# A change to a kernel

A Trainium2 kernel in raw Bass. Each change is traced through the code before it is run; then its result is given, and at the end why.

## The inputs

From the reference program:

~~~python
kernel_name = 'mk_metaformer_d2_conv_nhwc512_r4_a82363'
~~~

The reference program's inputs, by name, type and shape:

~~~text
x: float32 [16, 16, 16, 128]
L0_conv_Wq: float32 [128, 64]
L0_conv_bq: float32 [64]
L0_conv_Wk: float32 [128, 64]
L0_conv_bk: float32 [64]
L0_conv_Wv: float32 [128, 64]
L0_conv_bv: float32 [64]
L0_conv_Wr: float32 [64, 128]
L0_conv_br: float32 [128]
L0_ffn_Wg: float32 [128, 8]
L0_ffn_W1: float32 [8, 128, 512]
L0_ffn_b1: float32 [8, 512]
L0_ffn_W2: float32 [8, 512, 128]
L0_ffn_b2: float32 [8, 128]
L1_conv_kernel: float32 [3, 3, 16, 128]
L1_conv_bias: float32 [128]
L1_ffn_W1: float32 [512, 128]
L1_ffn_b1: float32 [512]
L1_ffn_W2: float32 [512, 512]
L1_ffn_b2: float32 [512]
L1_ffn_W3: float32 [128, 512]
L1_ffn_b3: float32 [128]
~~~

## The kernel

This version passes the check below. Parts that the changes do not touch are left out, as marked.

~~~python
from contextlib import ExitStack
import concourse.bass as bass
from concourse import mybir
F32 = mybir.dt.float32
F16 = mybir.dt.float16
BF16 = mybir.dt.bfloat16
ACT = mybir.ActivationFunctionType
ALU = mybir.AluOpType
AX = mybir.AxisListType
B, HW, C = 16, 16, 128
NPOS = HW * HW
TOK = B * NPOS
TILE = 512
IPT = TILE // NPOS
NT = TOK // TILE
PAIRS = NT // 2
QT = TILE // 128
DIM = 64
NE, HID = 8, 512
MC = HID // 128
TAPS = 9
PAD = HW + 2
STEPS = NPOS - 1
DT = 1.0 / STEPS
SUM = 4 * B
FULL = 6 * B
SCALE_V = 2.0 ** 8
SCALE_Y = 2.0 ** 18
SCALE_U = 2.0 ** 16
COEF = (DT / 2, DT, DT / 6)
COEF_OF = (0, 0, 1, 2)
LN_CONV, LN_TOK = 1e-6, 1e-5
GROUPS = NT * NE
SPG = 2
# ... lines 35 to 43 stand in the diff
S_STAT = S_TAIL + 1
S_CONV = S_STAT + 2 * NT
S_OUT = S_CONV + 2 * B
CONV_START = 4
CONV_PER_SLOT = (2, 2, 3, 3, 2, 2, 3, 2, 2, 2, 2, 2)
OGB = 4
OG = B // OGB
S_PLAIN = S_OUT + OG
# ... lines 52 to 54 left out
def build(nc, scores, x, wkq, wv, wr, bkq, bv, br, wg, w1, b1, w2, b2, ck, cb, r1, r2, r3, r3n, rb1, rb2, rb3, ident,
          iota, sel_e, out):
    ctx = ExitStack()
    with ctx:
        def sb(name, shape, dt=F32):
            return ctx.enter_context(nc.sbuf_tensor(name, shape, dt))
        def sem(name):
            return ctx.enter_context(nc.semaphore(name))
        X = sb("X", [128, TOK])
        N = sb("N", [128, TOK])
        ONES = sb("ONES", [128, 128])
        ID = sb("ID", [128, 128])
        D4 = sb("D4", [128, 4, TILE])
        SQ4 = sb("SQ4", [128, 4, TILE])
# ... lines 69 to 75 left out
        KQ = D
        V = sb("V", [DIM, 2, TILE])
# ... lines 78 to 96 left out
        W1HL, W2HL = sb("W1HL", [128, 2 * NE * HID], F16), sb("W2HL", [128, 2 * NE * HID], F16)
# ... lines 98 to 100 left out
        B1 = sb("B1", [128, NE * MC])
        B2 = sb("B2", [128, NE])
        B1E, B2E = sb("B1E", [128, MC]), sb("B2E", [128, 1])
# ... lines 104 to 108 left out
        G16 = G[:, 0:2048].bitcast(F16).rearrange("p (h m n) -> p h m n", h=2, m=MC)
# ... lines 110 to 115 left out
        NHL = sb("NHL", [128, TOK])
        W1F = NHL[:, :]
        NH = NHL[:, 0:TOK // 2].bitcast(F16)
        NL = NHL[:, TOK // 2:TOK].bitcast(F16)
# ... lines 120 to 122 left out
        NPF, NPH, NPL = (a.rearrange("p (y x) -> p y x", y=PAD) for a in
                         (G[:, 0:PADDED], G[:, PADDED:3 * PADDED // 2].bitcast(F16),
                          G[:, 3 * PADDED // 2:2 * PADDED].bitcast(F16)))
        CKH, CKL = sb("CKH", [128, TAPS * 128], F16), sb("CKL", [128, TAPS * 128], F16)
        PNH, PNL = sb("PNH", [128, PT], F16), sb("PNL", [128, PT], F16)
# ... lines 128 to 130 left out
        PGH = SQ[:, 0, :].bitcast(F16)[:, 0:2 * MC * PT].rearrange("p (a n) -> p a n", a=2)
        PGL = SQ[:, 1, :].bitcast(F16)[:, 0:2 * MC * PT].rearrange("p (a n) -> p a n", a=2)
        PACC = SD[:, 0, :].rearrange("p (e n) -> p e n", e=NE)
        PMO = sb("PMO", [128, PT])
        RH2, RL2 = sb("RH2", [128, MC, MC, 128], F16), sb("RL2", [128, MC, MC, 128], F16)
        RH3, RL3 = sb("RH3", [128, MC, 128], F16), sb("RL3", [128, MC, 128], F16)
        RHU = sb("RHU", [128, 3, MC, MC, 128], F16)
        RLU = sb("RLU", [128, 3, MC, MC, 128], F16)
        IDU, IDV = sb("IDU", [128, 128], BF16), sb("IDV", [128, 128], BF16)
        RB1, RB2 = sb("RB1", [128, MC]), sb("RB2", [128, MC])
        RB3, RB3D = sb("RB3", [128, 1]), sb("RB3D", [128, 1])
        G0 = sb("G0", [128, MC])
        CW = sb("CW", [128, MC, B])
        CI = sb("CI", [128, 4, MC, 2, B], F16)
# ... lines 145 to 150 stand in the diff
        Y = sb("Y", [128, B])
        YB = sb("YB", [128, B])
        UNSCALE = sb("UNSCALE", [128, B])
        HA, HB = sb("HA", [128, MC, 2, B], F16), sb("HB", [128, MC, 2, B], F16)
        HSS = sb("HSS", [128, MC, 2, B], F16)
        XIN = N[:, :].rearrange("p (t q c) -> p t q c", t=NT, q=QT)
        YS = N[:, :].rearrange("p (b s) -> p b s", b=B)
# ... lines 158 to 164 stand in the diff
        x_tr, x_c = sem("x_tr"), sem("x_c")
        ln_mean, ln_dev, ln_sq, ln_var, ln_log, ln_sd, ln_out = (
            sem("ln_" + k) for k in ("mean", "dev", "sq", "var", "log", "sd", "out"))
        at_pk, at_pv, at_kq, at_v, at_mk, at_mv, at_exp = (sem("at_" + k) for k in ("pk", "pv", "kq", "v", "mk", "mv", "exp"))
        at_tr, at_tk, at_prod, at_rp, at_gd, at_gds = (sem("at_" + k) for k in ("tr", "tk", "prod", "rp", "gd", "gds"))
        at_o, at_ot, at_y, at_x = (sem("at_" + k) for k in ("o", "ot", "y", "x"))
        g_l, g_v, g_e, g_ss, g_st, g_stc, g_sc = (sem("g_" + k) for k in ("l", "v", "e", "ss", "st", "stc", "sc"))
        pm_n, pm_s, pm_h, pm_g, pm_hi, pm_lo, pm_w, pm_e, pm_x, pm_ln, cv_p = (
# ... lines 173 to 186 stand in the diff
            return bass.ts(2 * i + par, TILE)
        SMALL = [(WKQ[:, :], wkq), (WV[:, :], wv), (WR[:, :], wr), (BKQ[:, :], bkq),
                 (BV[:, :], bv), (BR[:, :], br), (WG[:, :], wg), (B1[:, :], b1), (B2[:, :], b2),
                 (CB[:, :], cb), (IOTA[:, :], iota), (SELE[:, :, :], sel_e)]
        ODE = [(RB1[:, :], rb1), (RB2[:, :], rb2), (RB3[:, :], rb3), (R1K[:, :], r1), (R2F, r2), (R3F, r3), (R3N, r3n)]
        flat_w, quarters = "p e m n -> p (e m n)", "p (q n) -> p q n"
        def quarter(q):
            parts = [(W1H.rearrange(flat_w), W1L.rearrange(flat_w), W1F, SCALE_M),
                     (W2H.rearrange(flat_w), W2L.rearrange(flat_w), W2F, SCALE_M),
                     (RH2[:].rearrange(flat_w), RL2[:].rearrange(flat_w), R2F, SCALE_V),
                     (RH3[:].rearrange("p m n -> p (m n)"), RL3[:].rearrange("p m n -> p (m n)"), R3F, DT / 6 * SCALE_Y),
                     (CKH[:, :], CKL[:, :], CK[:, :, :].rearrange("p t n -> p (t n)"), SCALE_C)]
            return [(*(a.rearrange(quarters, q=4)[:, bass.ds(q, 1)] for a in p[:3]), p[3]) for p in parts]
        def fused_quarter(q):
            return [(*(a[:, c, bass.ds(q, 1)].rearrange("p k m n -> p k (m n)") for a in (RHU, RLU)),
                     W13F[:, bass.ds(q, 1)], SCALE_U * COEF[c]) for c in range(3)]
# ... lines 203 to 209 left out
        def count(s, j, layer, h):
            return 16 * s + 4 * j + 2 * layer + h + 1
# ... lines 212 to 220 left out
        def moe_round(step, expert, i, late=True):
            def beside(slot):
                if late:
# ... lines 224 to 227 left out
        def moe_tail(step, expert):
            step(S_TAIL, False, lambda slot: expert(GROUPS - 1, slot + SLOTS))
        @block.sync
        def _(sp):
            sp.dma_start(ID[:, :], ident).then_inc(id_in, 16)
            for t in range(NT):
                sp.dma_start(XIN[:, t], x[t * TILE:(t + 1) * TILE, :].rearrange("(q p) c -> p q c", p=128)).then_inc(x_in[t], 16)
            for dst, src in SMALL:
                sp.dma_start(dst, src).then_inc(w_in, 16)
            for dst, src in ODE:
                sp.dma_start(dst, src).then_inc(rk_in, 16)
# ... lines 239 to 260 left out
        def _(gp):
            nc.gpsimd.memset(CK[:, :, :], 0.0).then_inc(ck_zero, 1)
            g = nc.gpsimd
            gp.wait_ge(rk_in, 16 * len(ODE))
            gp.wait_ge(mw_in, 32)
            gp.wait_ge(ck_in, 16 * 8)
            for q in range(4):
                for hi, _lo, src, scale in quarter(q):
                    t = g.tensor_scalar(hi, src, scale, None, ALU.mult)
# ... lines 270 to 281 stand in the diff
            def gelu_low(i, m):
                gp.wait_ge(mo_f, MC * i + m + 1)
                g.tensor_tensor(GL[:, m], GF[:, m % 2], GH[:, m], ALU.subtract).then_inc(mo_lo, 1)
            def add(i):
                gp.wait_ge(mo_y, PIECES * (i + 1))
                tok = bass.ts(i // NE if isinstance(i, int) else gp.snap(i // NE), TILE)
                g.tensor_tensor(X[:, tok], X[:, tok], TMP, ALU.add).then_inc(mo_x, 1)
# ... lines 289 to 314 stand in the diff
                g.tensor_tensor(X[:, tok], X[:, tok], TMPC, ALU.add).then_inc(cv_x, 1)
            gp.wait_ge(cv_x, B)
# ... lines 317 to 325 stand in the diff
        @block.tensor
        def _(pe):
            mm = nc.tensor.matmul
            def layer_norm(p, beside):
                def mean(t):
                    mm(PS[t][:, :], ONES[:, :], X[:, bass.ts(t, TILE)], start=True, stop=True).then_inc(ln_mean, 1)
                for t in range(NT // 2):
                    mean(t)
                for t in range(NT):
                    pe.wait_ge(ln_sq, NT * p + t + 1)
                    mm(PS[t][:, :], ONES[:, :], SQ4[:, t % 4], start=True, stop=True).then_inc(ln_var, 1)
# ... lines 337 to 341 left out
            for t in range(NT):
# ... lines 343 to 345 left out
                for q in range(QT):
                    tr = nc.tensor.transpose(PA[t % 2][:, bass.ts(q, 128)], XIN[:, t, q], ID[:, :])
# ... lines 348 to 350 left out
            def fuse(half):
                if half == 0:
                    pe.wait_ge(rk_in, 16 * len(ODE))
                    pe.wait_ge(ln_log, NT // 2)
                    for k in range(MC):
                        t = mm(PS[k][:, :], R3N[:, bass.ts(k, 128)], R1K[:, :], start=True, stop=True)
# ... lines 357 to 359 left out
            def project(i):
                for par in range(2):
                    mm(PS[4 + par][:, :], WKQ[:, :], N[:, tile(i, par)], start=True, stop=True).then_inc(at_pk, 1)
                for par in range(2):
                    mm(PS[6 + par][0:DIM, :], WV[:, :], N[:, tile(i, par)], start=True, stop=True).then_inc(at_pv, 1)
            def attention_round(i, nxt=True):
                for par in range(2):
                    pe.wait_ge(at_exp, 2 * i + par + 1)
                    for q in range(QT):
                        t = nc.tensor.transpose(PA[par][:, bass.ts(q, 128)], KQ[:, par, bass.ts(q, 128)], ID[:, :])
# ... lines 370 to 372 left out
                for par in range(2):
                    pe.wait_ge(at_tk, 2 * i + par + 1)
                    for b in range(IPT):
                        for h in range(2):
                            t = mm(PB[par][0:DIM, bass.ts(b, DIM)], TK[:, par, 2 * b + h, 0:DIM],
                                   TK[:, par, 2 * b + h, DIM:128], start=(h == 0), stop=(h == 1))
                    t.then_inc(at_gd, 1)
                for par in range(2):
                    pe.wait_ge(at_gds, 2 * i + par + 1)
                    for b in range(IPT):
                        t = mm(PA[par][:, bass.ts(b, NPOS)], GD[:, par, b], V[:, par, bass.ts(b, NPOS)],
                               start=True, stop=True)
                    t.then_inc(at_o, 1)
                for par in range(2):
                    pe.wait_ge(at_ot, 2 * i + par + 1)
                    mm(PB[par][:, :], WR[:, :], OT[:, par], start=True, stop=True).then_inc(at_y, 1)
# ... lines 389 to 395 left out
            def logits(half):
                if half == 0:
                    pe.wait_ge(w_lo, 4)
                    pe.wait_ge(ln_log, NT + NT // 2)
                    for m in range(MC):
                        t = mm(PS[1][:, m:m + 1], R1K[:, bass.ts(m, 128)], RB3[:, :], start=(m == 0), stop=(m == MC - 1))
                    t.then_inc(rk_g0, 1)
                for t in range(NT // 2 * half, NT // 2 * (half + 1)):
                    pe.wait_ge(ln_out, NT + t + 1)
                    for n in range(QT * t, QT * (t + 1)):
                        r = mm(PS[0][:, bass.ts(n, NE)], N[:, bass.ts(n, 128)], WG[:, :], start=True, stop=True)
# ... lines 407 to 409 left out
            def turn(half):
                for b in range(B):
                    t = nc.tensor.transpose(PS[4 + b // 4][0:NE, bass.ts(b % 4, 128)], GP[:, 2 * b + half], ID[:, :])
                    if b % 4 == 3:
                        t.then_inc(g_st, 1)
            pe.wait_ge(g_ss, 1)
            turn(0)
            pe.wait_ge(g_stc, 4)
            for e in range(NE):
                t = mm(PS[3][:, bass.ts(e, PT)], SELE[:, e], STC[:, :], start=True, stop=True)
# ... lines 420 to 422 left out
            def down(e):
                pe.wait_ge(pm_lo, e + 1)
                acc = PS[2][:, bass.ts(e, PT)]
                for m in range(MC):
                    c = bass.ts(m, PT)
                    mm(acc, W2H[:, e, m], PGH[:, e % 2, c], start=(m == 0), stop=False)
                    mm(acc, W2L[:, e, m], PGH[:, e % 2, c], start=False, stop=False)
                    t = mm(acc, W2H[:, e, m], PGL[:, e % 2, c], start=False, stop=(m == MC - 1))
                t.then_inc(pm_w, 1)
            for e in range(NE):
                if e >= 2:
                    pe.wait_ge(pm_g, e - 1)
                for m in range(MC):
                    h = PS[e % 2][:, bass.ts(m, PT)]
                    mm(h, W1H[:, e, m], PNH[:, :], start=True, stop=False)
                    mm(h, W1L[:, e, m], PNH[:, :], start=False, stop=False)
                    t = mm(h, W1H[:, e, m], PNL[:, :], start=False, stop=True)
# ... lines 440 to 446 left out
            mm(PA[0][:, 0:PT], ONES[:, :], XP[:, :], start=True, stop=True).then_inc(ln_mean, 1)
            pe.wait_ge(ln_sq, 2 * NT + 1)
            mm(PB[0][:, 0:PT], ONES[:, :], SQ[:, 0, 0:PT], start=True, stop=True).then_inc(ln_var, 1)
            pe.wait_ge(ck_in, 16 * 8)
            pe.wait_ge(pm_ln, 1)
            for n in range(SUB):
                y, x_ = n // 2, n % 2
                t = mm(PA[1][:, 0:B], CK[:, 3 * (y + 1) + x_ + 1], corners(PMO[:, :])[:, :, y, x_],
# ... lines 455 to 457 left out
            mm(PA[0][:, 0:B], ONES[:, :], X1[:, :], start=True, stop=True).then_inc(ln_mean, 1)
            pe.wait_ge(ln_sq, 2 * NT + 2)
            mm(PB[0][:, 0:B], ONES[:, :], SQ[:, 0, 0:B], start=True, stop=True).then_inc(ln_var, 1)
            pe.wait_ge(rk_y, 1)
            for m in range(MC):
                t = mm(PS[3][:, bass.ts(m, B)], R1K[:, bass.ts(m, 128)], Y[:, :], start=(m == 0), stop=(m == MC - 1))
            t.then_inc(rk_u0, 1)
            PP, PK = (PS[0:2], PS[2:4]), PS[4]
            W = 2 * 2 * B
# ... lines 467 to 473 stand in the diff
                        for k in ks:
                            mm(out[m // 2][:, 2 * B * (m % 2):2 * B * (m % 2) + B], lo[:, k, m], src[:, k, 0],
                               start=False, stop=False)
                def high(ks, ms, stop):
                    for m in ms:
                        for k in ks:
                            t = mm(out[m // 2][:, bass.ts(m % 2, 2 * B)], hi[:, k, m], src[:, k], start=False,
                                   stop=(stop and m % 2 == 1 and k == 3))
                    return t
                pe.wait_ge(rk_hi, count(s, j, lay, 0))
                low((0, 1), range(MC))
# ... lines 485 to 491 stand in the diff
                pe.wait_ge(rk_lo, count(s, j, lay, 1))
                high((2, 3), (0, 1), True).then_inc(rk_p, 1)
                high((1,), (3,), False)
# ... lines 495 to 506 stand in the diff
                    pe.wait_ge(mo_y, PIECES * g)
                for lay, m, k in PE_ORDER[slot] if slot < SLOTS else ():
                    if lay == 0:
                        if k == 0 and m >= 2:
                            pe.wait_ge(mo_f, MC * g + m - 1)
                        w = (W1L if k == 1 else W1H)
                        v = (NL if k == 2 else NH)[:, bass.ts(g // NE, TILE)]
# ... lines 514 to 523 left out
                    t = mm(out[:, :], w, v, start=start, stop=stop)
                    if k == 2 and lay == 0:
                        t.then_inc(mo_h, 1)
                    elif stop:
                        t.then_inc(mo_acc, 1)
            def keep_clock():
                mm(PS[7][:, :], CKH[:, 0:128], CKL[:, 0:TILE], start=True, stop=True)
            def statistics(t, slot):
                if 4 <= slot < 11 or slot == SLOTS - 1:
                    keep_clock()
                if slot < 4:
                    r = mm(PS[5][:, bass.ts(slot, 128)], ONES[:, :], X[:, bass.ds(t * TILE + 128 * slot, 128)],
# ... lines 536 to 539 left out
                if 0 <= q < 4:
                    if q == 0:
                        pe.wait_ge(st_sq, t + 1)
                    r = mm(PS[6][:, bass.ts(q, 128)], ONES[:, :], SQ[:, 0, bass.ts(q, 128)], start=True, stop=True)
                    if q == 3:
                        r.then_inc(st_var, 1)
            def conv(t, slot):
# ... lines 547 to 550 left out
                for n in range(begin, begin + CONV_PER_SLOT[c]) if c >= 0 else ():
# ... lines 552 to 557 left out
                    r = mm(PS[5][:, 0:NPOS], (CKL if k == 1 else CKH)[:, bass.ts(tap, 128)],
                           (NPL if k == 2 else NPH)[:, dy:dy + HW, dx:dx + HW], start=(n == 0), stop=(n == 3 * TAPS - 1))
                    if n == 3 * TAPS - 1:
                        r.then_inc(cv_p2, 1)
            def step(s, first, beside=lambda slot: None, r=0):
                for j in range(4):
# ... lines 564 to 588 stand in the diff
            pe.wait_ge(n_lo, 1)
            pe.wait_ge(g_sc, 8)
            step(0, True)
            moe_round(step, expert, -1, late=False)
            with pe.Fori(0, GROUPS - 1) as i:
                moe_round(step, expert, i)
# ... lines 595 to 600 left out
            with pe.Fori(0, B) as t:
                for r in range(2):
                    step(S_CONV + 2 * t + r, False, lambda slot, t=t: conv(t, slot), r)
            def give(i, slot):
                keep_clock()
                q = slot - 2
                if 0 <= q < OGB:
                    if q == 0:
                        pe.wait_ge(o_s, i + 1)
                    r = nc.tensor.transpose(PS[5][:, bass.ts(q, 128)], FIRST_SUM[:, q], ID[:, :])
                    if q == OGB - 1:
                        r.then_inc(o_tr, 1)
                if slot == 7:
                    pe.wait_ge(o_c, i + 1)
            with pe.Fori(0, OG) as i:
                step(S_OUT + i, False, lambda slot, i=i: give(i, slot))
# ... lines 617 to 624 stand in the diff
                    t = nc.tensor.transpose(PS[i][:, bass.ts(q, 128)], second_sum(i)[:, q], ID[:, :])
                t.then_inc(o_tr, 1)
        @block.scalar
        def _(act):
            A = nc.scalar.activation
            def layer_norm(p, eps):
# ... lines 631 to 701 left out
            for e in range(NE):
# ... lines 703 to 705 left out
                for m in range(MC):
                    c = bass.ts(m, PT)
                    t = A(PGF[:, e % 2, c], PS[e % 2][:, c], ACT.Gelu, bias=B1[:, MC * e + m:MC * e + m + 1], scale=1.0 / SCALE_M)
# ... lines 709 to 721 left out
            def expert(g, slot):
                first = isinstance(g, int) and g == 0
                if slot in ACT_ORDER:
                    m, full = ACT_ORDER[slot]
# ... lines 726 to 728 left out
                    else:
                        act.wait_ge(mo_h, MC * g + m + 1)
                        if m == 0:
                            act.wait_ge(b1e, g + 1)
                            if not first:
                                act.wait_ge(mo_acc, g)
                    A(GF[:, m % 2] if full else GH[:, m], PS[5 + m % 2][:, :], ACT.Gelu,
                      bias=B1E[:, m:m + 1], scale=1.0 / SCALE_M).then_inc(mo_f if full else mo_hi, 1)
            def statistics(t, slot):
                if slot == 10:
                    act.wait_ge(st_dev, t + 1)
                    A(SQ[:, 0], DD[:, bass.ts(t, TILE)], ACT.Square).then_inc(st_sq, 1)
                if slot == 14:
                    act.wait_ge(st_var, t + 1)
                    nc.scalar.copy(LV[:, bass.ts(t, TILE)], PS[6][:, :]).then_inc(cn_v, 1)
# ... lines 744 to 752 left out
            def step(s, first, beside=lambda slot: None, r=0):
                for j in range(4):
                    for lay, hi, scale in ((0, HA, SCALE_U), (1, HB, SCALE_V)):
                        for h in range(2):
                            act.wait_ge(rk_r, count(s, j, lay, h))
                            src, full = (PSUM[:, 2 * lay + h, c:c + 2 * B].rearrange("p (m b) -> p m b", m=2) for c in (SUM, FULL))
                            A(hi[:, 2 * h:2 * h + 2, 0], src, ACT.Tanh, scale=1.0 / scale).then_inc(rk_hi, 1)
                            A(full, src, ACT.Tanh, scale=1.0 / scale).then_inc(rk_f, 1)
                        beside(8 * r + 2 * j + lay)
            act.wait_ge(w_lo, 4)
            step(0, True)
            moe_round(step, expert, -1, late=False)
# ... lines 765 to 775 left out
            with act.Fori(0, B) as t:
                for r in range(2):
                    step(S_CONV + 2 * t + r, False, lambda slot, t=t: conv(t, slot), r)
# ... lines 779 to 782 left out
            with act.Fori(0, OG) as i:
                step(S_OUT + i, False, lambda slot, i=i: give(i, slot))
            with act.Fori(S_PLAIN, STEPS) as s:
# ... lines 786 to 790 left out
        def _(dve):
            v = nc.vector
            TT, TS, STT = v.tensor_tensor, v.tensor_scalar, v.scalar_tensor_tensor
            def layer_norm(p):
                for i in range(NT // 4):
                    for k in range(4):
                        dve.wait_ge(ln_mean, NT * p + 4 * i + k + 1)
                        TT(D4[:, k], X[:, bass.ts(4 * i + k, TILE)], PS[4 * i + k][:, :], ALU.subtract).then_inc(ln_dev, 1)
                    for k in range(4):
                        dve.wait_ge(ln_sd, NT * p + 4 * i + k + 1)
                        TT(N[:, bass.ts(4 * i + k, TILE)], D4[:, k], SQ4[:, k], ALU.mult).then_inc(ln_out, 1)
# ... lines 802 to 808 left out
            def maxima(i, which):
                src, done, at_m = ((KQ, at_kq, at_mk), (V, at_v, at_mv))[which]
                for par in range(2):
                    dve.wait_ge(done, 2 * i + par + 1)
                    v.tensor_reduce(NM[:, par, bass.ts(which, IPT)], src[0:DIM, par].rearrange("p (b n) -> p b n", b=IPT),
                                    AX.X, ALU.max, negate=True).then_inc(at_m, 1)
            def attention_round(i, nxt=True):
                if nxt:
                    maxima(i + 1, 0)
                for par in range(2):
                    dve.wait_ge(at_rp, 2 * i + par + 1)
                    dve.wait_ge(at_gd, 2 * i + par + 1)
                    for b in range(IPT):
                        t = TS(GD[:, par, b, 0:DIM], PB[par][0:DIM, bass.ts(b, DIM)], RP[:, par, b:b + 1], None, ALU.mult)
                    t.then_inc(at_gds, 1)
                for hi, lo, src, scale in fused_quarter(i):
                    t = TS(hi, src, scale, None, ALU.mult)
# ... lines 826 to 834 left out
            def residual(i):
                for par in range(2):
                    dve.wait_ge(at_y, 2 * i + par + 1)
                    STT(X[:, tile(i, par)], PB[par][:, :], BR[:, :], X[:, tile(i, par)], ALU.add, ALU.add).then_inc(at_x, 1)
            def low_halves(i):
                dve.wait_ge(w_hi, i + 1)
                for hi, lo, src, scale in quarter(i):
                    STT(lo, src, scale, hi, ALU.mult, ALU.subtract)
                dve.wait_ge(u_hi, i + 1)
                for hi, lo, src, scale in fused_quarter(i):
                    t = STT(lo, src, scale, hi, ALU.mult, ALU.subtract)
                t.then_inc(w_lo, 1)
            def reciprocals(i):
                for par in range(2):
                    dve.wait_ge(at_exp, 2 * i + par + 1)
                    TT(RP[:, par], SE[:, par, 0:IPT], SE[:, par, IPT:2 * IPT], ALU.mult).then_inc(at_prod, 1)
# ... lines 851 to 856 left out
            dve.wait_ge(w13_out, MC)
            with dve.Fori(0, PAIRS - 1) as i:
                attention_round(i)
            attention_round(PAIRS - 1, False)
            dve.wait_ge(at_x, NT)
# ... lines 862 to 884 stand in the diff
                ins.then_inc(g_v, 1)
                dve.wait_ge(g_v, links[0])
            ALL = [128, NT * QT, NE]
            def wide(k):
                return GR[:, k].unsqueeze(2).to_broadcast(ALL)
# ... lines 890 to 893 left out
            link(TT(GA[:, :, :], LOGITS, wide(0), ALU.subtract))
            dve.wait_ge(g_e, 1)
            link(v.tensor_reduce(GR[:, 1], GP[:, :, :], AX.X, ALU.add))
            link(v.reciprocal(GR[:, 1], GR[:, 1]))
            link(TT(GP[:, :, :], GP[:, :, :], wide(1), ALU.mult))
            link(v.tensor_reduce(GR[:, 2], GP[:, :, :], AX.X, ALU.max))
            link(TT(GA[:, :, :], GP[:, :, :], wide(2), ALU.is_lt))
            link(STT(GA[:, :, :], GA[:, :, :], float(NE), IO, ALU.mult, ALU.add))
            link(v.tensor_reduce(GR[:, 3], GA[:, :, :], AX.X, ALU.min))
            link(TT(GO[:, :, :], IO, wide(3), ALU.is_equal))
            link(STT(GQ[:, :, :], GO[:, :, :], -2.0, GP[:, :, :], ALU.mult, ALU.add))
            link(v.tensor_reduce(GR[:, 4], GQ[:, :, :], AX.X, ALU.max))
            link(TT(GA[:, :, :], GQ[:, :, :], wide(4), ALU.is_lt))
            link(STT(GA[:, :, :], GA[:, :, :], float(NE), IO, ALU.mult, ALU.add))
            link(v.tensor_reduce(GR[:, 5], GA[:, :, :], AX.X, ALU.min))
            link(TT(GQ[:, :, :], IO, wide(5), ALU.is_equal))
            link(TT(GO[:, :, :], GO[:, :, :], GQ[:, :, :], ALU.add))
            link(STT(GR[:, 6], GR[:, 2], 1e-6, GR[:, 4], ALU.add, ALU.add))
            link(v.reciprocal(GR[:, 6], GR[:, 6]))
            link(TS(GR[:, 6], GR[:, 6], 1.0 / SCALE_M, None, ALU.mult))
            link(TT(GP[:, :, :], GP[:, :, :], GO[:, :, :], ALU.mult))
            TT(GP[:, :, :], GP[:, :, :], wide(6), ALU.mult).then_inc(g_ss, 1)
# ... lines 916 to 921 stand in the diff
                    dve.wait_ge(pm_w, e - 1)
# ... lines 923 to 928 stand in the diff
            dve.wait_ge(pm_e, 1)
            dve.wait_ge(pm_s, 1)
            TT(PACC, PACC, PS[3][:, :].rearrange("p (e n) -> p e n", e=NE), ALU.mult).then_inc(pm_e, 1)
            dve.wait_ge(pm_e, 2)
            v.tensor_reduce(PMO[:, :], PACC.rearrange("p e n -> p n e"), AX.X, ALU.add).then_inc(pm_e, 1)
            dve.wait_ge(pm_e, 3)
            TT(corners(XP[:, :]), corner(X[:, :]), corners(PMO[:, :]), ALU.add).then_inc(pm_x, 1)
            for n, (width, src, out) in enumerate(((PT, XP, PMO), (B, X1, Y))):
                dve.wait_ge(ln_mean, 2 * NT + n + 1)
                dve.wait_ge(pm_x, n + 1)
                TT(D[:, 0, 0:width], src[:, :], PA[0][:, 0:width], ALU.subtract).then_inc(ln_dev, 1)
                dve.wait_ge(ln_sd, 2 * NT + n + 1)
                TT(out[:, :], D[:, 0, 0:width], SD[:, 0, 0:width], ALU.mult).then_inc(pm_ln if n == 0 else rk_y, 1)
                if n == 0:
                    dve.wait_ge(cv_p, 1)
                    STT(X1[:, :], PA[1][:, 0:B], CB[:, :], corners(XP[:, :])[:, :, 0, 0], ALU.add, ALU.add).then_inc(pm_x, 1)
            dve.wait_ge(rk_y, 1)
            TS(YB[:, :], Y[:, :], SCALE_Y, None, ALU.mult)
            dve.wait_ge(rk_u0, 1)
            TT(US[:, :].rearrange("p (m b) -> p m b", m=MC), PS[3][:, 0:MC * B].rearrange("p (m b) -> p m b", m=MC),
               RB1[:, :].unsqueeze(2).to_broadcast([128, MC, B]), ALU.add).then_inc(rk_us, 1)
            dve.wait_ge(rk_us, 14)
            US3 = US[:, :].rearrange("p (m b) -> p m b", m=MC)
            v.tensor_copy(AI[:, :, 0], US3).then_inc(rk_us, 1)
            dve.wait_ge(rk_us, 15)
            TT(AI[:, :, 1], US3, AI[:, :, 0], ALU.subtract).then_inc(rk_ai, 1)
            BOTH = PSUM[:, 0:2, SUM:SUM + 2 * B]
            FULLB = PSUM[:, 2:4, FULL:FULL + 2 * B]
            def quad(a):
                if len(a.shape) == 2:
                    return a.rearrange("p (h m b) -> p h m b", h=2, m=2)
                if a.shape[1] == 2:
# ... lines 961 to 967 stand in the diff
                    dve.wait_ge(mo_f, MC * g + MC)
                    v.tensor_copy(B1E[:, :], B1[:, bass.ts((g + 1) % NE, MC)]).then_inc(b1e, 1)
                h = slot - ACC_SLOT
                if 0 <= h < PIECES:
                    if h == 0:
                        dve.wait_ge(b2e, g + 1)
                        dve.wait_ge(mo_acc, g + 1)
                        dve.wait_ge(sc_in, 16 * g + 16)
                    c = bass.ts(h, TILE // PIECES)
                    STT(TMP[:, c], PS[7][:, c], B2E[:, :], SC[:, c], ALU.add, ALU.mult).then_inc(mo_y, 1)
                if slot == SCALE_SLOT and not last:
                    dve.wait_ge(mo_y, PIECES * (g + 1))
                    dve.wait_ge(mo_x, g + 1)
                    v.tensor_copy(B2E[:, :], B2[:, bass.ds((g + 1) % NE, 1)]).then_inc(b2e, 1)
            def statistics(t, slot):
                if slot in (3, 4, 7, 9):
# ... lines 984 to 986 left out
                    tok = bass.ds(t * TILE + 128 * q, 128)
                    r = TT(DD[:, tok], X[:, tok], PS[5][:, bass.ts(q, 128)], ALU.subtract)
                    if q == 3:
                        r.then_inc(st_dev, 1)
            def conv(t, slot):
                if slot in (1, 2):
# ... lines 993 to 996 left out
                    src = [a.rearrange("p (y x) -> p y x", y=8) for a in
                           (DD[:, bass.ds(t * NPOS + 128 * q, 128)], SD[:, 0, bass.ts(q, 128)])]
                    r = TT(NPF[:, 1 + y:9 + y, 1:HW + 1], src[0], src[1], ALU.mult)
                    if q == 1:
                        r.then_inc(cn_f, 1)
            def summed_low():
                TT(quad(HSS[:, :, 1]), quad(SF), quad(HSS[:, :, 0]), ALU.subtract).then_inc(rk_hs, 1)
# ... lines 1004 to 1010 stand in the diff
                        for h in range(2):
                            bank = PSUM[:, 2 * lay + h]
                            dve.wait_ge(rk_p, count(s, j, lay, h))
# ... lines 1014 to 1022 stand in the diff
                        for h in range(2):
                            dve.wait_ge(rk_f, count(s, j, lay, h))
                            full = PSUM[:, 2 * lay + h, FULL:FULL + 2 * B].rearrange("p (m b) -> p m b", m=2)
                            sl = slice(2 * h, 2 * h + 2)
                            TT(hi[:, sl, 1], full, hi[:, sl, 0], ALU.subtract).then_inc(rk_lo, 1)
# ... lines 1028 to 1056 stand in the diff
            with dve.Fori(0, GROUPS - 1) as i:
                moe_round(step, expert, i)
            moe_tail(step, expert)
            with dve.Fori(0, NT) as t:
                for r in range(2):
                    step(S_STAT + 2 * t + r, False, lambda slot, t=t: statistics(t, slot), r)
            with dve.Fori(0, B) as t:
                for r in range(2):
                    step(S_CONV + 2 * t + r, False, lambda slot, t=t: conv(t, slot), r)
            with dve.Fori(S_OUT, STEPS) as s:
                step(s, False)
# ... lines 1068 to 1073 stand in the diff
                TT(second_sum(i), half_images(X, i, 1), half_images(N, i, 1), ALU.add).then_inc(o_s, 1)
def kernel(**inputs):
    import numpy as np
    import concourse.bacc as bacc
    from concourse.bass_utils import run_bass_kernel_spmd
    f = {k: np.asarray(a) for k, a in inputs.items()}
# ... lines 1080 to 1110 left out
    scores = nc.dram_tensor("scores", (GROUPS, TILE), F32).ap()
# ... lines 1112 to 1114 left out
~~~

## The check

Each version is built for the chip and then run in the instruction-level simulator with its race detector on. The run must end, and the outputs must be finite and agree with the reference within bounds. A version can fail by a data race, a semaphore race, a deadlock, NaN or inf, wrong values, a read of memory that it has not written, or a refusal by the build. The simulator fills memory that was never written with NaN and refuses most reads of bytes that still belong to an earlier tile.

## Change 1, to the kernel above

~~~diff
--- before.py
+++ after.py
@@ -35,9 +35,9 @@
 SLOTS = 8 * SPG
 SCALE_M = 2.0 ** 8
 PRODUCTS = [(layer, m, k) for layer in range(2) for m in range(MC) for k in range(3)]
-PER_SLOT = (1, 2, 2, 1, 1, 1, 2, 2, 2, 1, 2, 1, 1, 1, 2, 2)
+PER_SLOT = (0, 2, 2, 1, 2, 1, 2, 1, 2, 2, 2, 1, 2, 1, 2, 1)
 PE_ORDER = [PRODUCTS[sum(PER_SLOT[:n]):sum(PER_SLOT[:n + 1])] for n in range(SLOTS)]
-ACT_ORDER = {1: (0, False), 2: (0, True), 3: (1, False), 4: (1, True), 6: (2, False), 7: (2, True), 8: (3, False),
+ACT_ORDER = {2: (0, False), 3: (0, True), 4: (1, False), 5: (1, True), 6: (2, False), 7: (2, True), 8: (3, False),
              9: (3, True)}
 BIAS_SLOT, ACC_SLOT, PIECES, SCALE_SLOT = 12, SLOTS + 1, 4, SLOTS + 7
 S_TAIL = 1 + SPG * GROUPS
@@ -145,6 +145,7 @@
         R1K = sb("R1K", [128, HID])
         UI = sb("UI", [128, MC, 2, B], F16)
         AI = sb("AI", [128, MC, 2, B], F16)
+        UT = sb("UT", [128, MC, 2, B], F16)
         US = sb("US", [128, MC * B])
         VS = sb("VS", [128, MC * B])
         FS = sb("FS", [128, MC * B])
@@ -158,7 +159,7 @@
         PSUM = ctx.enter_context(nc.psum_tensor("PSUM", [128, 8, 512], F32))
         PS = [PSUM[:, i] for i in range(8)]
         PA, PB = PS[0:2], PS[2:4]
-        AF, SF = PS[4][:, MC * B:2 * MC * B], PS[4][:, 2 * MC * B:3 * MC * B]
+        SF = PS[4][:, 2 * MC * B:3 * MC * B]
         id_in, w_in, rk_in, mw_in, ck_in = (sem(k) for k in ("id_in", "w_in", "rk_in", "mw_in", "ck_in"))
         x_in = [sem(f"x_in{t}") for t in range(NT)]
         ck_zero, consts, w_hi, u_hi, w_lo = (sem(k) for k in ("ck_zero", "consts", "w_hi", "u_hi", "w_lo"))
@@ -173,14 +174,14 @@
             sem("pm_" + k) for k in ("n", "s", "h", "g", "hi", "lo", "w", "e", "x", "ln", "conv"))
         n_hi, n_lo, st_out, sc_in = (sem(k) for k in ("n_hi", "n_lo", "st_out", "sc_in"))
         mo_h, mo_hi, mo_f, mo_lo, mo_acc, mo_y, mo_x = (sem("mo_" + k) for k in ("h", "hi", "f", "lo", "acc", "y", "x"))
-        b1e, b2e = sem("b1e"), sem("b2e")
+        b1e, b2e, b2s = sem("b1e"), sem("b2e"), sem("b2s")
         st_mean, st_dev, st_sq, st_var = (sem("st_" + k) for k in ("mean", "dev", "sq", "var"))
         cn_v, cn_s, cn_f, cn_h, cn_l, np_zero = (sem(k) for k in ("cn_v", "cn_s", "cn_f", "cn_h", "cn_l", "np_zero"))
         cv_p2, cv_y, cv_x = sem("cv_p2"), sem("cv_y"), sem("cv_x")
         rk_13, w13_out, rk_g0, rk_us = sem("rk_13"), sem("w13_out"), sem("rk_g0"), sem("rk_us")
         rk_p, rk_r, rk_hi, rk_f, rk_lo = (sem("rk_" + k) for k in ("p", "r", "hi", "f", "lo"))
         rk_u0, rk_ai, rk_uh, rk_u = (sem("rk_" + k) for k in ("u0", "ai", "uh", "u"))
-        rk_s, rk_hs, rk_k, rk_y, rk_ys = (sem("rk_" + k) for k in ("s", "hs", "k", "y", "ys"))
+        rk_s, rk_hs, rk_k, rk_yd, rk_y, rk_ys = (sem("rk_" + k) for k in ("s", "hs", "k", "yd", "y", "ys"))
         o_s, o_tr, o_c, o_out = (sem("o_" + k) for k in ("s", "tr", "c", "out"))
         block = ctx.enter_context(nc.Block())
         def tile(i, par):
@@ -270,12 +271,18 @@
                 t.then_inc(w_hi, 1)
             gp.wait_ge(ln_out, 2 * NT)
             gp.wait_ge(w_lo, 4)
+            gp.wait_ge(g_ss, 1)
             g.tensor_copy(NH, N[:, :]).then_inc(n_hi, 1)
             gp.wait_ge(n_hi, 1)
-            g.tensor_tensor(NL, N[:, :], NH, ALU.subtract).then_inc(n_lo, 1)
+            for t in range(NT):
+                r = g.tensor_tensor(NL[:, bass.ts(t, TILE)], N[:, bass.ts(t, TILE)], NH[:, bass.ts(t, TILE)], ALU.subtract)
+            r.then_inc(n_lo, 1)
             gp.wait_ge(rk_y, 1)
             gp.wait_ge(n_lo, 1)
             nc.gpsimd.tensor_copy(YS[:, :, 0], Y[:, :]).then_inc(rk_ys, 1)
+            def base_low(s):
+                gp.wait_ge(rk_u, 4 * s + 3)
+                g.tensor_tensor(AI[:, :, 1], VS[:, :].rearrange("p (m b) -> p m b", m=MC), AI[:, :, 0], ALU.subtract).then_inc(rk_ai, 1)
             def store(s):
                 gp.wait_ge(rk_y, s + 1)
                 g.tensor_tensor(YS[:, :, bass.ds(s, 1)], YB[:, :].unsqueeze(2), UNSCALE[:, :].unsqueeze(2), ALU.mult).then_inc(rk_ys, 1)
@@ -289,26 +296,32 @@
             def moe_round(i, late=True):
                 s = SPG * (i + 1) + 1
                 gelu_low(i + 1, 0)
+                base_low(s)
                 if late:
                     add(i)
                 gelu_low(i + 1, 1)
                 store(s)
                 gelu_low(i + 1, 2)
                 gelu_low(i + 1, 3)
+                base_low(s + 1)
                 store(s + 1)
+            base_low(0)
             moe_round(-1, False)
             with gp.Fori(0, GROUPS - 1) as i:
                 moe_round(i)
+            base_low(S_TAIL)
             add(GROUPS - 1)
             store(S_TAIL)
             g.memset(NPH, 0.0).then_inc(np_zero, 1)
             g.memset(NPL, 0.0).then_inc(np_zero, 1)
             with gp.Fori(S_STAT, S_CONV) as s:
+                base_low(s)
                 store(s)
             with gp.Fori(0, B) as t:
                 gp.wait_ge(cn_h, t + 1)
                 g.tensor_tensor(inside(NPL), inside(NPF), inside(NPH), ALU.subtract).then_inc(cn_l, 1)
                 for r in range(2):
+                    base_low(S_CONV + 2 * t + r)
                     store(S_CONV + 2 * t + r)
                 gp.wait_ge(cv_y, t + 1)
                 tok = bass.ts(t, NPOS)
@@ -317,9 +330,11 @@
             gp.wait_ge(rk_ys, S_CONV)
             with gp.Fori(0, OG) as i:
                 g.tensor_tensor(FIRST_SUM, half_images(X, i, 0), half_images(N, i, 0), ALU.add).then_inc(o_s, 1)
+                base_low(S_OUT + i)
                 store(S_OUT + i)
                 gp.wait_ge(o_tr, i + 1)
             with gp.Fori(S_PLAIN, STEPS) as s:
+                base_low(s)
                 store(s)
             gp.wait_ge(rk_y, STEPS + 1)
             g.tensor_tensor(YS[:, :, STEPS], YB[:, :], UNSCALE[:, :], ALU.mult).then_inc(rk_ys, 1)
@@ -467,7 +482,7 @@
             def inject(lay, ident, what, start):
                 for h in range(2):
                     mm(PP[lay][h][:, 0:W], ident[:, :], what[:, 2 * h:2 * h + 2], start=start, stop=False)
-            def layer(s, j, lay, hi, lo, src, late):
+            def layer(s, j, lay, hi, lo, src):
                 out = PP[1 - lay]
                 def low(ks, ms):
                     for m in ms:
@@ -485,7 +500,6 @@
                 pe.wait_ge(rk_hi, count(s, j, lay, 1))
                 low((2, 3), (0, 1))
                 low((2,), (2,))
-                late()
                 pe.wait_ge(rk_lo, count(s, j, lay, 0))
                 high((0, 1), (0, 1, 2), False)
                 high((0,), (3,), False)
@@ -495,12 +509,13 @@
                 low((3,), (2,))
                 low((2, 3), (3,))
                 high((2, 3), (2, 3), True).then_inc(rk_p, 1)
-            def state_product(part):
+            def state_high():
                 for k in range(MC):
-                    t = mm(PK[:, 0:B], (RL3 if part == 1 else RH3)[:, k], HSS[:, k, part // 2],
-                           start=(part == 0 and k == 0), stop=(part == 2 and k == MC - 1))
-                if part == 2:
-                    t.then_inc(rk_k, 1)
+                    mm(PK[:, 0:2 * B], RH3[:, k], HSS[:, k], start=(k == 0), stop=False)
+            def state_low():
+                for k in range(MC):
+                    t = mm(PK[:, 0:B], RL3[:, k], HSS[:, k, 0], start=False, stop=(k == MC - 1))
+                t.then_inc(rk_k, 1)
             def expert(g, slot):
                 first = isinstance(g, int) and g == 0
                 if slot == SLOTS // 2 and not first:
@@ -564,25 +579,24 @@
                     if j or not first:
                         pe.wait_ge(rk_s, 4 * s + j)
                     inject(1, IDV, CI[:, 3], True)
-                    if j == 2 and not first:
-                        state_product(1)
                     beside(8 * r + 2 * j)
-                    layer(s, j, 0, RH2, RL2, HA, lambda: None)
+                    layer(s, j, 0, RH2, RL2, HA)
                     if j == 1 and not first:
                         pe.wait_ge(rk_hs, s)
-                        state_product(0)
+                        state_high()
                     if j == 2 and not first:
-                        state_product(2)
+                        state_low()
                     beside(8 * r + 2 * j + 1)
-                    pe.wait_ge(rk_u, 4 * s + j + 1)
-                    inject(0, IDU, CI[:, COEF_OF[j]], True)
                     if j < 3:
+                        pe.wait_ge(rk_u, 4 * s + j + 1)
+                        inject(0, IDU, CI[:, COEF_OF[j]], True)
                         inject(0, IDU, UI, False)
-                    def late(j=j):
-                        if j == 3:
-                            pe.wait_ge(rk_ai, s + 2)
-                            inject(0, IDU, AI, False)
-                    layer(s, j, 1, RHU[:, COEF_OF[j]], RLU[:, COEF_OF[j]], HB, late)
+                    else:
+                        pe.wait_ge(rk_ai, s + 2)
+                        pe.wait_ge(rk_u, 4 * s + 4)
+                        inject(0, IDU, AI, True)
+                        inject(0, IDU, UT, False)
+                    layer(s, j, 1, RHU[:, COEF_OF[j]], RLU[:, COEF_OF[j]], HB)
             pe.wait_ge(rk_ai, 1)
             for h in range(2):
                 mm(PP[0][h][:, 0:W], IDU[:, :], AI[:, 2 * h:2 * h + 2], start=True, stop=True).then_inc(rk_p, 1)
@@ -617,8 +631,8 @@
             with pe.Fori(S_PLAIN, STEPS) as s:
                 step(s, False, lambda slot: keep_clock())
             pe.wait_ge(rk_hs, STEPS)
-            for part in range(3):
-                state_product(part)
+            state_high()
+            state_low()
             for i in range(OG):
                 pe.wait_ge(o_s, OG + i + 1)
                 for q in range(OGB):
@@ -862,23 +876,26 @@
             layer_norm(1)
             dve.wait_ge(rk_g0, 1)
             dve.wait_ge(rk_in, 16 * len(ODE))
-            TS(IDU[:, :], ID[:, :], SCALE_U, None, ALU.mult)
-            TS(IDV[:, :], ID[:, :], SCALE_V, None, ALU.mult)
-            v.tensor_copy(B1E[:, :], B1[:, 0:MC]).then_inc(b1e, 1)
-            TS(B2[:, :], B2[:, :], SCALE_M, None, ALU.mult)
-            v.memset(UNSCALE[:, :], 1.0 / SCALE_Y)
-            TS(RB3D[:, :], RB3[:, :], DT * SCALE_Y, None, ALU.mult)
             v.tensor_copy(G0[:, :], PS[1][:, 0:MC]).then_inc(rk_us, 1)
-            dve.wait_ge(rk_us, 1)
-            v.tensor_copy(B2E[:, :], B2[:, 0:1]).then_inc(b2e, 1)
-            for n in range(4):
+            def identities():
+                dve.wait_ge(rk_us, 1)
+                TS(IDU[:, :], ID[:, :], SCALE_U, None, ALU.mult)
+                TS(IDV[:, :], ID[:, :], SCALE_V, None, ALU.mult)
+                v.tensor_copy(B1E[:, :], B1[:, 0:MC]).then_inc(b1e, 1)
+                TS(B2[:, :], B2[:, :], SCALE_M, None, ALU.mult)
+                v.memset(UNSCALE[:, :], 1.0 / SCALE_Y)
+                TS(RB3D[:, :], RB3[:, :], DT * SCALE_Y, None, ALU.mult).then_inc(b2s, 1)
+                dve.wait_ge(b2s, 1)
+                v.tensor_copy(B2E[:, :], B2[:, 0:1]).then_inc(b2e, 1)
+            def constant(i):
+                n = (0, 1, 3, 2)[i]
                 src = (G0 if n < 3 else RB2)[:, :].unsqueeze(2).to_broadcast([128, MC, B])
                 TS(CW[:, :, :], src, COEF[n] if n < 3 else 1.0, None, ALU.mult).then_inc(rk_us, 1)
-                dve.wait_ge(rk_us, 2 + 3 * n)
+                dve.wait_ge(rk_us, 2 + 3 * i)
                 v.tensor_copy(CI[:, n, :, 0], CW[:, :, :]).then_inc(rk_us, 1)
-                dve.wait_ge(rk_us, 3 + 3 * n)
+                dve.wait_ge(rk_us, 3 + 3 * i)
                 TT(CI[:, n, :, 1], CW[:, :, :], CI[:, n, :, 0], ALU.subtract).then_inc(rk_us, 1)
-                dve.wait_ge(rk_us, 4 + 3 * n)
+                dve.wait_ge(rk_us, 4 + 3 * i)
             links = [0]
             def link(ins):
                 links[0] += 1
@@ -916,6 +933,7 @@
             v.tensor_copy(corners(PNH[:, :]), corner(N[:, :])).then_inc(pm_n, 1)
             dve.wait_ge(pm_n, 1)
             TT(corners(PNL[:, :]), corner(N[:, :]), corners(PNH[:, :]), ALU.subtract).then_inc(pm_n, 1)
+            identities()
             for e in range(NE):
                 dve.wait_ge(pm_g, e + 1)
                 if e >= 2:
@@ -923,6 +941,8 @@
                 v.tensor_copy(PGH[:, e % 2], PGF[:, e % 2]).then_inc(pm_hi, 1)
                 dve.wait_ge(pm_hi, e + 1)
                 TT(PGL[:, e % 2], PGF[:, e % 2], PGH[:, e % 2], ALU.subtract).then_inc(pm_lo, 1)
+                if 3 <= e < 7:
+                    constant(e - 3)
             dve.wait_ge(pm_w, NE)
             TT(PACC, PS[2][:, :].rearrange("p (e n) -> p e n", e=NE), B2[:, :].unsqueeze(2).to_broadcast([128, NE, PT]),
                ALU.add).then_inc(pm_e, 1)
@@ -961,7 +981,7 @@
                     return a.rearrange("p h (m b) -> p h m b", m=2)
                 return a.rearrange("p (h m) b -> p h m b", h=2)
             def two(a):
-                return a[:, :].rearrange("p (h n) -> p h n", h=2)
+                return a.rearrange("p (h n) -> p h n", h=2)
             def expert(g, slot):
                 last = isinstance(g, int) and g == GROUPS - 1
                 if slot == BIAS_SLOT and not last:
@@ -1004,7 +1024,10 @@
             def state(s):
                 dve.wait_ge(rk_k, s)
                 dve.wait_ge(rk_ys, s)
-                STT(YB[:, :], PS[4][:, 0:B], RB3D[:, :], YB[:, :], ALU.add, ALU.add).then_inc(rk_y, 1)
+                STT(YB[:, :], PS[4][:, 0:B], RB3D[:, :], YB[:, :], ALU.add, ALU.add).then_inc(rk_yd, 1)
+            def state_end(s):
+                dve.wait_ge(rk_yd, s)
+                TT(YB[:, :], PS[4][:, B:2 * B], YB[:, :], ALU.add).then_inc(rk_y, 1)
             def step(s, first, beside=lambda slot: None, r=0):
                 for j in range(4):
                     for lay, hi in ((0, HA), (1, HB)):
@@ -1014,9 +1037,6 @@
                             v.tensor_reduce(bank[:, SUM:SUM + 2 * B].rearrange("p (m b) -> p m b", m=2),
                                             bank[:, 0:4 * B].rearrange("p (m c b) -> p m b c", m=2, c=2),
                                             AX.X, ALU.add).then_inc(rk_r, 1)
-                        if lay == 1 and j == 3:
-                            dve.wait_ge(rk_u, 4 * s + 4)
-                            TT(quad(AI[:, :, 1]), quad(AF), quad(AI[:, :, 0]), ALU.subtract).then_inc(rk_ai, 1)
                         if lay == 0 and j == 0 and not first:
                             dve.wait_ge(rk_s, 4 * s)
                             summed_low()
@@ -1028,29 +1048,36 @@
                         if lay == 0:
                             if j == 0:
                                 TS(quad(UI[:, :, 0]), quad(BOTH), 1.0 / SCALE_U, None, ALU.mult).then_inc(rk_uh, 1)
-                                TS(two(VS), BOTH, -1.0 / 3.0 / SCALE_U, None, ALU.mult)
-                                dve.wait_ge(rk_uh, s + 1)
+                                STT(two(VS[:, :]), BOTH, -1.0 / 3.0 / SCALE_U, two(CW[:, :, :].rearrange("p m b -> p (m b)")), ALU.mult, ALU.add)
+                                dve.wait_ge(rk_uh, 2 * s + 1)
                                 STT(quad(UI[:, :, 1]), quad(BOTH), 1.0 / SCALE_U, quad(UI[:, :, 0]), ALU.mult,
                                     ALU.subtract).then_inc(rk_u, 1)
-                            elif j < 3:
-                                dve.wait_ge(rk_u, 4 * s + j)
-                                STT(two(VS), BOTH, j / 3.0 / SCALE_U, two(VS), ALU.mult, ALU.add).then_inc(rk_u, 1)
+                            elif j == 1:
+                                dve.wait_ge(rk_u, 4 * s + 1)
+                                STT(two(VS[:, :]), BOTH, 1.0 / 3.0 / SCALE_U, two(VS[:, :]), ALU.mult, ALU.add).then_inc(rk_u, 1)
+                            elif j == 2:
+                                dve.wait_ge(rk_u, 4 * s + 2)
+                                STT(quad(AI[:, :, 0]), quad(BOTH), 2.0 / 3.0 / SCALE_U, quad(VS[:, :]), ALU.mult, ALU.add)
+                                STT(two(VS[:, :]), BOTH, 2.0 / 3.0 / SCALE_U, two(VS[:, :]), ALU.mult, ALU.add).then_inc(rk_u, 1)
                             else:
-                                dve.wait_ge(rk_u, 4 * s + 3)
-                                STT(quad(AI[:, :, 0]), quad(BOTH), 1.0 / 3.0 / SCALE_U, quad(VS[:, :]), ALU.mult, ALU.add)
-                                STT(two(AF), BOTH, 1.0 / 3.0 / SCALE_U, two(VS), ALU.mult, ALU.add).then_inc(rk_u, 1)
+                                TS(quad(UT[:, :, 0]), quad(BOTH), 1.0 / 3.0 / SCALE_U, None, ALU.mult).then_inc(rk_uh, 1)
+                                dve.wait_ge(rk_uh, 2 * s + 2)
+                                STT(quad(UT[:, :, 1]), quad(BOTH), 1.0 / 3.0 / SCALE_U, quad(UT[:, :, 0]), ALU.mult,
+                                    ALU.subtract).then_inc(rk_u, 1)
                         else:
+                            if j == 2 and not first:
+                                state(s)
                             if j == 0:
-                                v.tensor_copy(two(FS), FULLB).then_inc(rk_s, 1)
+                                v.tensor_copy(two(FS[:, :]), FULLB).then_inc(rk_s, 1)
                             elif j < 3:
                                 dve.wait_ge(rk_s, 4 * s + j)
-                                STT(two(FS), FULLB, 2.0, two(FS), ALU.mult, ALU.add).then_inc(rk_s, 1)
+                                STT(two(FS[:, :]), FULLB, 2.0, two(FS[:, :]), ALU.mult, ALU.add).then_inc(rk_s, 1)
                             else:
                                 dve.wait_ge(rk_s, 4 * s + 3)
                                 TT(quad(HSS[:, :, 0]), quad(FULLB), quad(FS[:, :]), ALU.add)
-                                TT(two(SF), FULLB, two(FS), ALU.add).then_inc(rk_s, 1)
+                                TT(two(SF), FULLB, two(FS[:, :]), ALU.add).then_inc(rk_s, 1)
                             if j == 2 and not first:
-                                state(s)
+                                state_end(s)
                         beside(8 * r + 2 * j + lay)
             step(0, True)
             moe_round(step, expert, -1, late=False)
@@ -1068,6 +1095,7 @@
             dve.wait_ge(rk_s, 4 * STEPS)
             summed_low()
             state(STEPS)
+            state_end(STEPS)
             dve.wait_ge(cv_x, B)
             dve.wait_ge(rk_ys, STEPS + 1)
             for i in range(OG):
~~~

### Trace

1. The diff, in order.
- `PER_SLOT` and `ACT_ORDER` shift expert products and Gelus over slots.
- `UT` is new in SBUF; `AF` (bank 4) goes; semaphores `b2s` and `rk_yd` are new.
- GpSimd: adds `wait_ge(g_ss, 1)`, makes `NL` in 8 pieces, gains `base_low`, which writes `AI[:, :, 1]`, in every step loop.
- PE: `late` goes; the state product becomes `state_high` (bank 4, columns 0:32) and `state_low` (0:16); j=3 injects `AI` and `UT`, not `CI[:, 2]`.
- DVE: setup moves to `identities()` and `constant(i)`; `two` takes an AP; `state` splits off `state_end`; the `VS`, `AI`, `UT` arithmetic changes.

2. Slot tables. `PER_SLOT` sums to 24, the length of `PRODUCTS`. By slot the product indices are: 1: 0,1; 2: 2,3; 3: 4; 4: 5,6; 5: 7; 6: 8,9; 7: 10; 8: 11,12; 9: 13,14; then on to 23 at slot 15. `mo_h` comes at indices 2, 5, 8, 11, that is slots 2, 4, 6, 8, where ACT does its `False` Gelus. Index 6 (slot 4) waits `mo_f` of m=0, ACT slot 3; index 9 (slot 6) waits m=1, ACT slot 5. PE slot 4 issues index 5 before index 6, so ACT slot 4 is not circular. Index 12, first into bank 7, is still in slot 8, behind `pe.wait_ge(mo_y, PIECES * g)`.

3. `rk_ai` values. DVE gives 1 at setup and `base_low(s)` one each, so s=0 gives 2 and the PE wait `s + 2` fits. The calls cover 0; 1,2; i=0..62 gives 3..128; `S_TAIL`=129; 130..145; 146..177; 178..181; 182..254. Each step occurs once. Can different increments meet the wait for 1? GpSimd's first increment needs `rk_u` 3, which needs `rk_p` after PE passed that wait. No.

4. `rk_u` and `rk_uh`. Per step `rk_u` rises at j=0,1,2,3 to 4s+1..4s+4. `base_low` waits 4s+3, carried by the second STT of j=2, behind the `AI[:, :, 0]` write on the same queue; ScalarE/VectorE queues are strict FIFO in the Trainium skill's PSUM page. `rk_uh` now rises twice a step, and waits are 2s+1 and 2s+2: step 0 gives 1, 2; step 254 gives 509, 510.

5. Is `VS` or `AI` overwritten in step s+1 while GpSimd reads it? DVE j=0 of s+1 waits `rk_p` from `layer(s, 3, 1)`. PE issued that after `pe.wait_ge(rk_ai, s + 2)`, so `base_low(s)` has completed. The same chain covers PE reading old `AI` and `UT`, because matmuls complete in program order.

6. Can j=3 clear banks 0,1 while DVE reads `BOTH`? PE waits `rk_u` 4s+4 before `inject(0, IDU, AI, True)`; that increment rides on the last `BOTH` reader, the low half of `UT`. Both `UT` halves are written by then, with the `rk_uh` wait between them.

7. Does GpSimd's new ordering lock a round? It runs gelu 0, `base_low(s)`, `add(i)`, gelu 1, `store(s)`, gelu 2, gelu 3, `base_low(s+1)`, `store(s+1)`. `base_low(s)` needs DVE slot 4 and gelu 0 needs ACT slot 3; both precede PE's need at step s, j=3. `add(i)` needs DVE pieces at slots 1..4. Gelu 3 needs ACT slot 9, and `base_low(s+1)` is needed only after PE slot 15. PE slot 15 may want `mo_lo` of m=3, which is ahead of `base_low(s+1)`. The DVE slot 7 wait on `mo_x` needs `add(i)`, after `base_low(s)`, whose input exists since slot 4. No cycle.

8. Conv and output loops. `gp.wait_ge(cn_h, t + 1)` stands before `base_low(S_CONV + 2t)`, needed at slot 7. DVE finishes `NPF` in slot 2; the ACT line with `cn_h` is left out. PE's third product reads `NPL` at slot 11, and `NPL` is made from `NPH` after `cn_h`, so its use requires `cn_h` only before slot 11; that `cn_h` comes before j=3 of the first step is likely. The output loop waits `o_tr` only after `store`, fed by PE slots 2..5. It closes.

9. `state` and `state_end`. At step s `rk_yd` reaches s, with the last at 255=`STEPS`; `rk_y` goes to s+1, as `store(s)` waits. `state(s)` waits `rk_ys` s, reached by `store(s-1)`, so `YB` is not changed under the store. Before `state_end` the sum is incomplete, but only `rk_y` lets GpSimd read.

10. Bank 4. `state_high` runs after `rk_hs` s, that is after the `SF` read and after step s-1's `state_end` on DVE. DVE next touches the bank in `state(s)`, after `rk_k`. The `SF` write is in j=3, later. No two engines meet. Only `state_high` k=0 has start; its bits cover columns 0:32, and no other start goes to bank 4 before `state_low`, which accumulates 0:16. Columns 16:32 hold `RH3` times the low half; `state_end` adds them. The sum equals the old three products. `HSS[:, :, 0]` is rewritten in j=3 after `rk_k`.

11. Does `state(s)` ahead of the `FS` update block? PE issues `state_low` before `layer(s, 2, 1)` and needs nothing from this `rk_s`. No.

12. Setup order. `rk_us` is 1 for `G0`, then 2..13 from four `constant` calls, so the later 14 and 15 fit. Order (0,1,3,2) leaves `CW` = `COEF[2]` times `G0`, the term `CI[:, 2]` injected before. `B2` is scaled before `b2s`, then copied to `B2E`, and the `PACC` use comes later. `UNSCALE`, `IDU`, `CI` precede `rk_y` and `rk_ai` on the DVE queue. `NH` written after `g_ss` is only later than before, and `g_ss` needs nothing of it.

13. Arithmetic. Before: -1/3 a0 + 1/3 a1 + 2/3 a2 + 1/3 a3 in `AI`, plus `CI[:, 2]`. Now `AI` has the first three plus `CW`, and `UT` has 1/3 a3. `AI` low is updated `VS` minus `AI` high, the same sum. `j / 3` at j=1,2 equals the new constants.

14. Operands. `two(CW...)` is [128, 2, 32] like `BOTH`; each new DVE op has one PSUM input; `base_low` is SBUF only, legal for GpSimd. `UT` costs 256 bytes per partition.

15. The riskiest new access is GpSimd's read of `VS` and `AI[:, :, 0]` beside the DVE; it closes by `pe.wait_ge(rk_ai, s + 2)` and the following `rk_p`. Nothing found fails; the forecast is a pass, with the left-out lines as the remaining doubt.

Verdict before the run: it passes the check (chance of passing: 85 in 100).

### Result

The version passed the check. It also gave the right result on a Trainium2 chip.

## Why change 1 passed

A near version failed with a data race:

~~~text
RaceCondition: Single-core race (core 0)
READ(B2) without proper synchronization with prior op WRITE(B2) which is DVE instruction #165, but this READ is only synchronized with DVE instructions through #160.
Prior Instruction I-7230 : DVE TensorScalarPtr out=[dt.float32@B2_set:[[8, 128], [1, 8]]] in=[dt.float32@B2_set:[[8, 128], [1, 8]], 256] op0=AluOpType.mult reverse0=False op1=AluOpType.bypass reverse1=False apply_transpose=False is_tensor_scalar_addr=False is_scalar_tensor_tensor=False is_tensor_tensor_scan=False negate_second_output=False 
Current Instruction I-7233 : DVE TensorCopy out=[dt.float32@B2E_set:[[1, 128], [1, 1]]] in=[dt.float32@B2_set:[[8, 128], [1, 1]]]  update:S[b2e]++1
~~~

From that version to this one:

~~~diff
--- before.py
+++ after.py
@@ -175,5 +175,5 @@
         n_hi, n_lo, st_out, sc_in = (sem(k) for k in ("n_hi", "n_lo", "st_out", "sc_in"))
         mo_h, mo_hi, mo_f, mo_lo, mo_acc, mo_y, mo_x = (sem("mo_" + k) for k in ("h", "hi", "f", "lo", "acc", "y", "x"))
-        b1e, b2e = sem("b1e"), sem("b2e")
+        b1e, b2e, b2s = sem("b1e"), sem("b2e"), sem("b2s")
         st_mean, st_dev, st_sq, st_var = (sem("st_" + k) for k in ("mean", "dev", "sq", "var"))
         cn_v, cn_s, cn_f, cn_h, cn_l, np_zero = (sem(k) for k in ("cn_v", "cn_s", "cn_f", "cn_h", "cn_l", "np_zero"))
@@ -594,6 +594,6 @@
                     else:
                         pe.wait_ge(rk_ai, s + 2)
+                        pe.wait_ge(rk_u, 4 * s + 4)
                         inject(0, IDU, AI, True)
-                        pe.wait_ge(rk_u, 4 * s + 4)
                         inject(0, IDU, UT, False)
                     layer(s, j, 1, RHU[:, COEF_OF[j]], RLU[:, COEF_OF[j]], HB)
@@ -885,5 +885,6 @@
                 TS(B2[:, :], B2[:, :], SCALE_M, None, ALU.mult)
                 v.memset(UNSCALE[:, :], 1.0 / SCALE_Y)
-                TS(RB3D[:, :], RB3[:, :], DT * SCALE_Y, None, ALU.mult)
+                TS(RB3D[:, :], RB3[:, :], DT * SCALE_Y, None, ALU.mult).then_inc(b2s, 1)
+                dve.wait_ge(b2s, 1)
                 v.tensor_copy(B2E[:, :], B2[:, 0:1]).then_inc(b2e, 1)
             def constant(i):
~~~

The easiest place to break was `B2` inside `identities()`. `TS(B2[:, :], B2[:, :], SCALE_M, None, ALU.mult)` writes it, and `v.tensor_copy(B2E[:, :], B2[:, 0:1])` reads it on the same DVE queue.

In the old kernel the increment of `rk_us` on the `G0` copy came after the scaling, and `dve.wait_ge(rk_us, 1)` stood before the `B2E` copy. The change moves that wait to the head of `identities()`, ahead of the scaling, so it no longer covers `B2`.

This version replaces it. `RB3D`, issued after the scaling, carries `.then_inc(b2s, 1)`, and `dve.wait_ge(b2s, 1)` precedes the copy. The near version has neither. The diff also moves `pe.wait_ge(rk_u, 4 * s + 4)` ahead of `inject(0, IDU, AI, True)`, the order that step 6 relies on; the message says nothing about that line. Its message names exactly this pair: DVE instruction #165, I-7230, writes `B2`; I-7233, the TensorCopy into `B2E`, is synchronized only through #160.

The deciding rule rests on the message and on the Trainium skill's VectorE page: on VectorE a read after a write needs a wait or an explicit drain between the two, since the DRAIN between two ops is no visibility fence. The page measured stale reads for consecutive ops and says that one intervening op also removes them; here two ops stand between, so it is the race detector that requires the wait. That the increment on `RB3D` also covers the earlier scaling is shown by this version's accepted run.

The trace in hindsight. The forecast was right. Step 12 decided it, with "`B2` is scaled before `b2s`, then copied to `B2E`", but it gave only the order. It did not say that `dve.wait_ge(rk_us, 1)` had moved ahead of the scaling, nor that the same-queue read needs a wait. Step 15 called the GpSimd read of `VS` the riskiest access, while the near version broke at `B2`. Step 4 drew completion from a strict FIFO line that speaks of queues; the pass bears out the increment on the second STT. Step 8 rested on left-out lines for `cn_h` and for the slot of the `NPL` product. The result settles the doubt left in step 15.

To carry over. When a change moves setup instructions around an existing wait on their own VectorE queue, check for each read of freshly written bytes that a wait or an explicit drain still stands between it and the write, the wait being on an increment carried by that write or by a later VectorE compute instruction, or on another engine's increment issued after that engine waited for one of these.
